# A change to a kernel

A Trainium2 kernel in raw Bass. Each change is traced through the code before it is run; then its result is given, and at the end why.

## The inputs

The reference program's inputs, by name, type and shape:

~~~text
x: float32 [1, 128, 256]
ctx_1024: float32 [1, 12544, 256]
fside_Bx16xSxS2_0: float32 [1, 16, 128, 12544]
mask_BxS2_bf1: bool [1, 12544]
L0_xattn_W_q: float32 [256, 256]
L0_xattn_W_k: float32 [256, 256]
L0_xattn_W_v: float32 [256, 256]
L0_attn_source_embedding: float32 [512, 256]
L0_attn_value_embedding: float32 [512, 256]
L0_attn_Wq: float32 [256, 1024]
L0_attn_bq: float32 [1024]
L0_attn_Wk: float32 [256, 1024]
L0_attn_bk: float32 [1024]
L0_attn_Wv: float32 [256, 1024]
L0_attn_bv: float32 [1024]
L0_attn_Wo: float32 [1024, 256]
L0_attn_bo: float32 [256]
L0_attn_ln_g: float32 [256]
L0_attn_ln_b: float32 [256]
L0_ffn_Wr: float32 [256, 8]
L0_ffn_Wg: float32 [8, 256, 512]
L0_ffn_Wu: float32 [8, 256, 512]
L0_ffn_Wd: float32 [8, 512, 256]
L0_ffn_Sg: float32 [256, 512]
L0_ffn_Su: float32 [256, 512]
L0_ffn_Sd: float32 [512, 256]
L1_xattn_Wq: float32 [256, 256]
L1_xattn_bq: float32 [256]
L1_xattn_Wk: float32 [256, 256]
L1_xattn_bk: float32 [256]
L1_xattn_Wv: float32 [256, 256]
L1_xattn_bv: float32 [256]
L1_xattn_Wo: float32 [256, 256]
L1_xattn_bo: float32 [256]
L1_attn_Win: float32 [256, 256]
L1_attn_bin_: float32 [256]
L1_attn_A_log: float32 [256, 64]
L1_attn_B: float32 [256, 64]
L1_attn_C: float32 [256, 64]
L1_attn_Dp: float32 [256]
L1_attn_dt: float32 [256]
L1_attn_Wout: float32 [256, 256]
L1_attn_bout: float32 [256]
L1_ffn_Wg: float32 [256, 8]
L1_ffn_bg: float32 [8]
L1_ffn_We: float32 [8, 256, 256]
L1_ffn_be: float32 [8, 256]
L2_xattn_Wq: float32 [256, 1024]
L2_xattn_Wk: float32 [256, 1024]
L2_xattn_Wv: float32 [256, 1024]
L2_xattn_Wo: float32 [1024, 256]
L2_attn_Wq: float32 [256, 16, 64]
L2_attn_Wkv_down: float32 [256, 64]
L2_attn_Wk_up: float32 [64, 16, 64]
L2_attn_Wv_up: float32 [64, 16, 64]
L2_attn_Wout: float32 [16, 64, 256]
L2_ffn_router_w: float32 [256, 16]
L2_ffn_router_b: float32 [16]
L2_ffn_w1: float32 [16, 256, 512]
L2_ffn_b1: float32 [16, 512]
L2_ffn_w2: float32 [16, 512, 256]
L2_ffn_b2: float32 [16, 256]
L3_xattn_Wq: float32 [256, 256]
L3_xattn_bq: float32 [256]
L3_xattn_Wk: float32 [256, 256]
L3_xattn_bk: float32 [256]
L3_xattn_Wv: float32 [256, 256]
L3_xattn_bv: float32 [256]
L3_xattn_Wo: float32 [256, 256]
L3_xattn_bo: float32 [256]
L3_attn_Wq: float32 [256, 256]
L3_attn_bq: float32 [256]
L3_attn_Wk: float32 [256, 256]
L3_attn_bk: float32 [256]
L3_attn_Wv: float32 [256, 256]
L3_attn_bv: float32 [256]
L3_attn_Wo: float32 [256, 256]
L3_attn_bo: float32 [256]
L3_ffn_Ws1: float32 [256, 1024]
L3_ffn_bs1: float32 [1024]
L3_ffn_Ws2: float32 [512, 256]
L3_ffn_bs2: float32 [256]
L3_ffn_We1: float32 [12, 256, 1536]
L3_ffn_be1: float32 [12, 1536]
L3_ffn_We2: float32 [12, 768, 256]
L3_ffn_be2: float32 [12, 256]
L3_ffn_Wr: float32 [256, 12]
L3_ffn_br: float32 [12]
~~~

## The kernel

This version passes the check below. Parts that the changes do not touch are left out, as marked.

~~~python
from contextlib import ExitStack, contextmanager
import numpy as np
import concourse.bass as bass
from concourse import mybir
F32 = mybir.dt.float32
BF16 = mybir.dt.bfloat16
U8 = mybir.dt.uint8
I32 = mybir.dt.int32
ALU = mybir.AluOpType
ACT = mybir.ActivationFunctionType
AX = mybir.AxisListType.X
P = 128
D = 256
KT = D // P
SK = 12544
HEADS = 16
CH = SK // P
# ... lines 18 to 33 left out
    def sb(self, name, shape, dt=F32):
        return self.ctx.enter_context(self.nc.sbuf_tensor(f"{self.name}_{name}", list(shape), dt))
# ... lines 36 to 44 left out
        ph = Phase(nc, ctx, name)
# ... lines 46 to 51 left out
def token_norm(nc, ph, com, xnT_ps, busy=18):
    stats, mv, rstd = ph.sb("stats", [P, 6]), ph.sb("mv", [P, 2]), ph.sb("rstd", [P, 1])
    norm_step, root_ready, xn_ready, xnT_in_psum, xnT_ready = (
        ph.sem(s) for s in ("norm_step", "root_ready", "xn_ready", "xnT_in_psum", "xnT_ready"))
# ... lines 56 to 80 left out
TURNS = 4
# ... lines 82 to 86 left out
        self.com, self.at = com, at
# ... lines 88 to 238 left out
        self.nc, self.com, self.a = nc, com, a
# ... lines 240 to 242 left out
        S = ph.sem
# ... lines 244 to 295 left out
def prepare_context(nc, com, a, scr):
    with phase(nc, "prep") as ph:
# ... lines 298 to 314 left out
        turn = ph.ps("turn", [P, TURNS, 512])
# ... lines 316 to 318 left out
        S = ph.sem
# ... lines 320 to 322 left out
        ctx_loaded, turn_in_psum, ctxT_stored = (
# ... lines 324 to 328 left out
        hi_ready, rest_ready, mid_ready, parts_ready = (
            S(s) for s in ("hi_ready", "rest_ready", "mid_ready", "parts_ready"))
        parts_stored = [S(f"parts_stored{i}") for i in range(2)]
        narrow_stored, held = S("narrow_values_stored"), S("held")
# ... lines 333 to 650 left out
def common(nc, ctx):
    class Shared:
        pass
    com, scr = Shared(), Shared()
    def sb(name, shape, dt=F32):
        return ctx.enter_context(nc.sbuf_tensor("all_" + name, shape, dt))
    com.x, com.xn, com.xnT = sb("x", [P, D]), sb("xn", [P, D]), sb("xnT", [P, KT, P])
    com.ident, com.identb = sb("ident", [P, P]), sb("identb", [P, P], BF16)
    com.S, com.mx0 = sb("S", [P, SK]), sb("mx0", [P, GRP])
    com.k_rev = sb("k_rev", [P, KT, P])
    scr.ctxT = nc.dram_tensor("scratch_ctxT", [P, KT, SK], F32).ap()
# ... lines 662 to 669 left out
def head_stream(nc, ph, com, heads, vw, att, v_src, q=None, k_half=None, k_loads=None, bias=None, ring=R, lag=LAG,
# ... lines 671 to 677 left out
    scores_ps = [ph.ps(f"scores{i}", [P, 512]) for i in range(2)] if q is not None or ctxT is not None else None
    out_ps = ph.ps("out", [P, 512])
    tiles = P // vw // 2 if vw < 64 else P // vw if vw < P else 1
    if tiles > 1:
        out_parts, select = ph.sb("out_parts", [P, P]), ph.sb("select", [P, vw])
        parts_ready, summed, cleared = ph.sem("parts_ready"), ph.sem("summed"), ph.sem("cleared")
# ... lines 684 to 686 left out
    S = ph.sem
    scores_full, scores_taken, negmax_ready, max_step = (
        S("scores_full"), S("scores_taken"), S("negmax_ready"), S("max_step"))
    exp_done, turned, weighed, rowsum_taken, out_step, out_taken = (
        S(s) for s in ("exp_done", "turned", "weighed", "rowsum_taken", "out_step", "out_taken"))
# ... lines 692 to 694 left out
    held, held_by_vector = S("held"), S("held_by_vector")
# ... lines 696 to 703 left out
    run.exp_done, run.out_taken, run.scores_full, run.negmax = exp_done, out_taken, scores_full, negmax
# ... lines 705 to 725 left out
    def load_head(sp, k, v, first=False):
# ... lines 727 to 738 left out
    def on_sync(sp):
        sp.sem_inc(scores_taken, 2)
        sp.sem_inc(weighed, ring)
        sp.sem_inc(rowsum_taken, 1)
        sp.sem_inc(out_taken, 1)
# ... lines 744 to 752 left out
    def scores(pe, h, c):
        if k_loads is not None and c % (GRP // 2) == 0:
            j = c // (GRP // 2)
            pe.wait_ge(k_loaded[j], (h + 1) * 16 * n_k)
        for b in (2 * c, 2 * c + 1):
            pe.wait_ge(scores_taken, h * 2 * GRP + b + 1)
            if ctxT is None:
                j, at = b // GRP, b % GRP
                nc.tensor.matmul(scores_ps[b % 2][:, 0:HB], q[:, bass.ds(h * P, P)],
                                 k_half[j][:, at * HB:(at + 1) * HB], start=True, stop=True).then_inc(scores_full, 1)
            else:
                for k in range(KT):
                    last = nc.tensor.matmul(scores_ps[b % 2][:, 0:HB], q_cur[:, k, :],
                                            ctxT[:, k, b * HB:(b + 1) * HB], start=(k == 0), stop=(k == KT - 1))
                last.then_inc(scores_full, 1)
    def turn(pe, h, c):
# ... lines 769 to 775 left out
    def weigh(pe, h, c):
# ... lines 777 to 780 left out
        if c == 0:
            pe.wait_ge(out_taken, h + 1)
# ... lines 783 to 793 left out
        last.then_inc(weighed, 1)
    def sum_tiles(pe, h):
        pe.wait_ge(parts_ready, h + 1)
        nc.tensor.matmul(sum_ps[:, 0:vw], out_parts[:, :], select[:, :], start=True, stop=True).then_inc(summed, 1)
    def tensor_head(pe, h, following):
        for c in range(GRP + lag):
            if c < GRP:
                turn(pe, h, c)
                if following:
                    scores(pe, h + 1, c)
            if c >= lag:
                weigh(pe, h, c - lag)
        if tiles > 1:
            sum_tiles(pe, h)
    def on_tensor(pe, before_scores=lambda pe, h: None):
        if tiles > 1:
            pe.wait_ge(cleared, 1)
        if more_scores:
            before_scores(pe, 0)
            for c in range(GRP):
                if ctx_loaded is not None and c % 2 == 0:
                    pe.wait_ge(ctx_loaded[c // 2], 16)
# ... lines 816 to 821 left out
    def copy_turned(eng, copy, h, c):
        eng.wait_ge(turned, h * GRP + c + 1)
        eng.wait_ge(weighed, h * GRP + c + 1)
# ... lines 825 to 840 left out
    def max_of(dve, h, rowmax_ap=None):
# ... lines 842 to 844 left out
        nc.vector.reduce_max(negmax[:, :], rowmax_ap, AX).then_inc(max_step, 1)
        dve.wait_ge(max_step, h + 1)
        nc.vector.tensor_scalar(negmax[:, :], negmax[:, :], -1.0, None, ALU.mult).then_inc(negmax_ready, 1)
    def leave(dve, h):
        dve.wait_ge(exp_done, h * GRP + GRP)
        nc.vector.reduce_sum(total[:, :], rowsum[:, :], AX).then_inc(rowsum_taken, 1)
# ... lines 851 to 853 left out
        dve.wait_ge(weighed, h * GRP + GRP + ring)
        product = out_ps
        if tiles > 1:
            product = sum_ps
            nc.vector.tensor_copy(out_parts[:, :], out_ps[:, 0:P]).then_inc(parts_ready, 1)
            dve.wait_ge(summed, h + 1)
        nc.vector.tensor_scalar(att[:, bass.ds(h * vw, vw)], product[:, 0:vw], inverse[:, 0:1], None,
                                ALU.mult).then_inc(out_taken, 1)
    def vector_head(dve, h, following):
        for c in range(GRP):
            if by[c] == "v":
                copy_turned(dve, nc.vector.tensor_copy, h, c)
            if following:
                take_scores(dve, h + 1, c)
        if following:
            max_of(dve, h + 1)
        leave(dve, h)
    def on_vector(dve):
        if tiles > 1:
            nc.vector.memset(out_ps[:, 0:P], 0.0)
            nc.vector.reduce_sum(select[:, :], com.ident[:, :].rearrange("p (a e) -> p e a", a=tiles)[:, 0:vw, :],
                                 AX).then_inc(cleared, 1)
# ... lines 876 to 885 left out
        dve.wait_ge(out_taken, heads + 1)
# ... lines 887 to 897 left out
    def on_scalar(act):
        if heads > 1:
            turn = 4
# ... lines 901 to 907 left out
def head_stream_turned(nc, ph, com, att, keys, q, sum_ps):
# ... lines 909 to 915 left out
    out_parts, select = ph.sb("out_parts", [P, P]), ph.sb("select", [P, VW])
    turned_ps = [ph.ps(f"turned{i}", [P, 1024]) for i in range(2)]
    scores_ps = [ph.ps(f"scores{i}", [P, 512]) for i in range(2)]
    out_ps = ph.ps("out", [P, 512])
    nmT_ps = sum_ps[:, 256:512].bitcast(BF16)
    S = ph.sem
    scores_full, scores_taken, nm_step, nm_ready, nmT_in_psum, q_ready = (
        S(s) for s in ("scores_full", "scores_taken", "nm_step", "nm_ready", "nmT_in_psum", "max_in_q"))
    turned_full, exp_done, weighed, parts_ready, summed, out_step, out_taken, cleared, held = (
        S(s) for s in ("turned_full", "exp_done", "weighed", "parts_ready", "summed", "out_step", "out_taken",
                       "cleared", "held"))
# ... lines 927 to 935 left out
    def on_sync(sp):
        sp.sem_inc(scores_taken, 2)
        sp.sem_inc(exp_done, 2)
        sp.sem_inc(weighed, ring)
        sp.sem_inc(parts_ready, 1)
# ... lines 941 to 953 left out
    def scores(pe, h, s, b):
        j, at = b // GRP, b % GRP
        if at == 0:
            pe.wait_ge(k_loaded[s][j], (h // 2 + 1 if isinstance(h, int) else h[0] + 1) * 16 * N_K)
        hh = h if isinstance(h, int) else h[0] * 2 + h[1]
        pe.wait_ge(scores_taken, hh * NB + b + 1)
        nc.tensor.matmul(scores_ps[b % 2][:, 0:HB], q[:, bass.ds(hh * P, P)],
                         kt[s][j][:, at * HB:(at + 1) * HB], start=True, stop=True).then_inc(scores_full, 1)
# ... lines 962 to 969 left out
    def weigh(pe, h, c):
        if c % (GRP // 2) == 0:
            pe.wait_ge(v_loaded[c // (GRP // 2)], h * 16 + 16)
        if c == 0:
            pe.wait_ge(parts_ready, h + 1)
        pe.wait_ge(exp_done, h * GRP + c + 1 + 2)
        for i in range(GC):
            k = c * GC + i
            at = k % tiles * (P // tiles)
            last = nc.tensor.matmul(out_ps[at:at + VW, 0:P], v_half[k // (CH // 2)][:, k % (CH // 2), :],
                                    pT[c % ring][:, i * P:(i + 1) * P], start=(k < tiles), stop=(k >= CH - tiles))
        last.then_inc(weighed, 1)
    def sum_tiles(pe, h):
        pe.wait_ge(parts_ready, h + 2)
        nc.tensor.matmul(sum_ps[:, 0:VW], out_parts[:, :], select[:, :], start=True, stop=True).then_inc(summed, 1)
# ... lines 985 to 1023 left out
    def take_scores(dve, h, b):
        dve.wait_ge(scores_full, h * NB + b + 1)
        nc.vector.reduce_max(rowmax[:, b:b + 1], scores_ps[b % 2][:, 0:HB], AX).then_inc(scores_taken, 1)
    def maxima(dve, h):
        n = 6
        dve.wait_ge(scores_taken, (h + 1) * NB + 2)
        nc.vector.reduce_max(nm[:, :], rowmax[:, :], AX).then_inc(nm_step, 1)
# ... lines 1031 to 1041 left out
    def leave_bank(dve, h):
        dve.wait_ge(weighed, h * GRP + GRP + ring)
        nc.vector.tensor_copy(out_parts[:, :], out_ps[:, 0:P]).then_inc(parts_ready, 1)
    def divide(dve, h):
        dve.wait_ge(summed, h + 1)
        nc.vector.reciprocal(inverse[:, :], sum_ps[:, VW - 1:VW]).then_inc(out_step, 1)
        dve.wait_ge(out_step, h + 1)
        nc.vector.tensor_scalar(att[:, bass.ds(h * 16, 16)], sum_ps[:, 0:16], inverse[:, 0:1], None,
                                ALU.mult).then_inc(out_taken, 1)
    def vector_head(dve, h, following, after, first):
        for c in range(GRP):
            if following:
                for b in range(first_bank[c], first_bank[c] + per_slot[c]):
                    take_scores(dve, h + 1, b)
            if c == 3 and not first:
                divide(dve, h - 1)
        if following:
            maxima(dve, h + 1)
            place_maxima(dve, h + 1)
        if after:
            for b in range(EARLY):
                take_scores(dve, h + 2, b)
        leave_bank(dve, h)
    def on_vector(dve):
        nc.vector.memset(out_ps[:, 0:P], 0.0)
        nc.vector.reduce_sum(select[:, :], com.ident[:, :].rearrange("p (a e) -> p e a", a=tiles)[:, 0:VW, :],
                             AX).then_inc(cleared, 1)
# ... lines 1069 to 1080 left out
        dve.wait_ge(out_taken, HEADS)
    def on_scalar(act):
        turn = 4
        with act.Fori(0, HEADS // turn) as g:
            for c in range(turn * GRP):
                act.wait_ge(turned_full, g * turn * GRP + c + 1)
                act.wait_ge(weighed, g * turn * GRP + c + 1)
# ... lines 1088 to 1091 left out
def l0_cross_attention(nc, com, a, scr, load_next):
    with phase(nc, "l0x") as ph:
        att = ph.sb("att", [P, D])
        attT = ph.sb("attT", [P, KT, P])
# ... lines 1096 to 1099 left out
        last_ps = ph.ps("last", [P, 512])
        wv_loaded, attT_in_psum, attT_ready, y_in_psum, x_ready = (
            ph.sem(s) for s in ("wv_loaded", "attT_in_psum", "attT_ready", "y_in_psum", "x_ready"))
        with nc.Block() as block:
# ... lines 1104 to 1109 left out
            def _(pe):
                run.on_tensor(pe)
                pe.wait_ge(run.out_taken, 2)
                for k in range(KT):
                    last = nc.tensor.transpose(last_ps[:, k * P:(k + 1) * P], att[:, k * P:(k + 1) * P], com.ident[:, :])
                last.then_inc(attT_in_psum, 1)
                pe.wait_ge(attT_ready, 1)
# ... lines 1117 to 1120 left out
                last.then_inc(y_in_psum, 1)
            @block.vector
            def _(dve):
                run.on_vector(dve)
                dve.wait_ge(attT_in_psum, 1)
                nc.vector.tensor_copy(attT[:, :, :].rearrange("p k n -> p (k n)"), last_ps[:, 0:D]).then_inc(attT_ready, 1)
                dve.wait_ge(y_in_psum, 1)
# ... lines 1128 to 1132 left out
def cross_attention_16(nc, com, a, scr, layer, begun, load_next, keys=None):
# ... lines 1134 to 1139 left out
    with phase(nc, n + "x") as ph:
        att = ph.sb("att", [P, D])
        attT = ph.sb("attT", [P, KT, P])
# ... lines 1143 to 1153 left out
        last_ps = ph.ps("last", [P, 512])
# ... lines 1155 to 1169 left out
        att_stored, att_read, att_ready, attT_in_psum, attT_ready, y_in_psum, x_step = (
            ph.sem(s) for s in ("att_stored", "att_read", "att_ready", "attT_in_psum", "attT_ready", "y_in_psum", "x_step"))
        rows_set = ph.sem("rows_set")
        with nc.Block() as block:
            @block.sync
            def _(sp):
# ... lines 1176 to 1179 left out
                if not masked:
                    sp.wait_ge(att_ready, 1)
                    sp.dma_start(scr.att1.rearrange("h t e -> t h e"),
                                 att[:, :].rearrange("t (h e) -> t h e", e=16)).then_inc(att_stored, 16)
                    sp.wait_ge(att_stored, 16)
                    sp.dma_start(att[:, :], scr.att1.rearrange("h (a b) e -> (h a) (b e)", b=16)).then_inc(att_read, 16)
            @block.tensor
            def _(pe):
# ... lines 1188 to 1218 left out
                last.then_inc(attT_in_psum, 1)
                pe.wait_ge(attT_ready, 1)
# ... lines 1221 to 1223 left out
                last.then_inc(y_in_psum, 1)
            @block.vector
            def _(dve):
# ... lines 1227 to 1251 left out
                nc.vector.tensor_tensor(att[:, :], att[:, :], bb["bv"][:, :], ALU.add).then_inc(att_ready, 1)
                dve.wait_ge(attT_in_psum, 1)
                nc.vector.tensor_copy(attT[:, :, :].rearrange("p k n -> p (k n)"), last_ps[:, 0:D]).then_inc(attT_ready, 1)
                nc.vector.tensor_tensor(com.x[:, :], com.x[:, :], bb["bo"][:, :], ALU.add).then_inc(x_step, 1)
                dve.wait_ge(x_step, 1)
                dve.wait_ge(y_in_psum, 1)
# ... lines 1258 to 1273 left out
def l2_cross_attention(nc, com, a, scr, ahead, spare, load_next):
    VW = 64
    W = HEADS * VW
    UNITS = 14
    SLOTS = 4
    def blocks_of(u):
        return 8 if u % 2 == 0 else 6
    def first_of(u):
        return u // 2 * 14 + u % 2 * 8
    def half_of(u):
        return blocks_of(u) // 2 * P
    with phase(nc, "l2x") as ph:
        S = ph.sem
        att = ph.sb("att", [P, W])
        ctx_loaded = ahead.loaded
        wk = ahead.wk
        q_all = ph.sb("q_all", [P, HEADS * P])
        keys = [spare[0][:, 0:512], ph.sb("keys", [P, 512])]
        out_parts = spare[1][:, 0:P]
        select = spare[1][:, P:P + VW]
# ... lines 1294 to 1299 stand in the diff
        ones, inverse = ph.sb("ones", [P, P]), ph.sb("inverse", [P, 1])
# ... lines 1301 to 1307 stand in the diff
            n = int(np.prod(shape))
            v = com.S[:, at[0]:at[0] + n]
            at[0] += n
            return v.rearrange("p (a b) -> p a b", a=shape[0])
        wq = scratch(KT, W)
        at[0] = 0
        wo, attT = scratch(8, D), scratch(8, P)
        def in_memory(u):
            n = first_of(u) * P
            return com.S[:, n:n + blocks_of(u) * P]
# ... lines 1318 to 1324 stand in the diff
        q_cur_ready, wk_cur_ready, keys_full, keys_copied = (
            S(s) for s in ("q_cur_ready", "wk_cur_ready", "keys_full", "keys_copied"))
        scores_full, maxed, stored, shifted, exp_done, weighed, added = (
# ... lines 1328 to 1335 stand in the diff
            @block.sync
            def _(sp):
                def load_values(h, odd, u, first=False):
                    j = (odd * UNITS + u) % SLOTS
                    if not first:
                        hold(sp, held, weighed, h * UNITS + u + 1 - SLOTS)
                    sp.dma_start(values[j][:, 0:blocks_of(u), :],
                                 scr.v["v2"][bass.ds(h, 1), :, first_of(u):first_of(u) + blocks_of(u), :]
                                 .rearrange("a p c e -> (a p) c e")).then_inc(v_loaded[j], 16)
                for odd in range(2):
                    for u in range(UNITS):
                        load_values(odd, odd, u, first=odd == 0 and u < SLOTS)
                with sp.Fori(1, HEADS // 2) as i:
# ... lines 1349 to 1357 stand in the diff
                def take_weights(h, odd):
                    nc.gpsimd.tensor_copy(wk_cur[odd][:, :, :], wk[:, :, bass.ds(h * VW, VW)]).then_inc(wk_cur_ready, 1)
                def take_query(h, odd):
                    nc.gpsimd.tensor_copy(q_cur[odd][:, :], q_all[:, bass.ds(h * P, P)]).then_inc(q_cur_ready, 1)
                def add(h, odd, u):
                    n = blocks_of(u) * P
                    hold(pool, held_by_pool, exp_done, h * UNITS + u + 1)
                    if u == 0:
                        nc.gpsimd.tensor_copy(sums[odd][:, 0:n], in_memory(u)).then_inc(added, 1)
                    else:
                        pool.wait_ge(added, h * UNITS + u)
                        nc.gpsimd.tensor_tensor(sums[odd][:, 0:n], sums[odd][:, 0:n], in_memory(u),
                                                ALU.add).then_inc(added, 1)
                def pool_head(h, odd, more=True, first=False):
                    if more:
                        pool.wait_ge(keys_full, (h + 1) * UNITS)
                        take_weights(h + 2, odd)
                        pool.wait_ge(scores_full, (h + 1) * UNITS)
                        take_query(h + 2, odd)
                    if not first:
                        pool.wait_ge(blocks_summed, h - 1)
                    for u in range(UNITS):
                        add(h, odd, u)
                nc.gpsimd.memset(ones[:, :], 1.0).then_inc(ones_set, 1)
                pool.wait_ge(wk_loaded, 16)
                for h in range(2):
                    take_weights(h, h)
                pool.wait_ge(q_ready, 2)
                for h in range(2):
                    take_query(h, h)
                for h in range(2):
                    pool_head(h, h, first=True)
# ... lines 1390 to 1397 stand in the diff
                    if u == 0:
                        pe.wait_ge(wk_cur_ready, h + 1)
                    if not (first and u < 2):
                        pe.wait_ge(keys_copied, h * UNITS + u - 1)
                    n = half_of(u)
                    for k in range(KT):
                        for half in range(2):
                            c = u % 2 * 1024 + half * n
                            last = nc.tensor.matmul(keys_ps[u % 2][half * VW:(half + 1) * VW, 0:n], wk_cur[odd][:, k, :],
                                                    ahead.piece[u // 2][:, k, c:c + n],
                                                    start=(k == 0), stop=(k == KT - 1))
                    last.then_inc(keys_full, 1)
                def scores(h, odd, u, first=False):
                    if u == 0:
                        pe.wait_ge(q_cur_ready, h + 1)
                    pe.wait_ge(keys_copied, h * UNITS + u + 1)
                    if not (first and u < 2):
                        pe.wait_ge(stored, h * UNITS + u - 1)
                    for i in range(blocks_of(u) // 2):
                        for half in range(2):
                            rows = slice(half * VW, (half + 1) * VW)
                            c = half * 512 + i * P
                            last = nc.tensor.matmul(scores_ps[u % 2][:, c:c + P], keys[u % 2][rows, i * P:(i + 1) * P],
                                                    q_cur[odd][rows, :], start=True, stop=True)
                    last.then_inc(scores_full, 1)
                def weigh(pair, odd, u):
                    h = pair * 2 + odd
                    m = odd * UNITS + u
                    pe.wait_ge(v_loaded[m % SLOTS], (pair * (2 * UNITS // SLOTS) + m // SLOTS + 1) * 16)
                    if u == 0 and not (isinstance(h, int) and h == 0):
                        pe.wait_ge(parts_ready, h)
                    pe.wait_ge(exp_done, h * UNITS + u + 1)
                    for i in range(blocks_of(u)):
                        k = first_of(u) + i
                        row = k % 2 * VW
                        last = nc.tensor.matmul(out_ps[row:row + VW, :], values[m % SLOTS][:, i, :],
                                                com.S[:, k * P:(k + 1) * P], start=(k < 2), stop=(k >= CH - 2))
                    last.then_inc(weighed, 1)
                def turn_top(h):
                    pe.wait_ge(top_ready, h + 1)
                    pe.wait_ge(out_taken, h)
                    nc.tensor.transpose(top_ps, top[:, :], com.ident[:, :]).then_inc(top_turned, 1)
                def spread_largest(h):
                    pe.wait_ge(diagonal_ready, h + 1)
                    nc.tensor.matmul(minus_ps, ones[:, :], diagonal[:, :], start=True, stop=True).then_inc(minus_full, 1)
                def sum_parts(h):
                    pe.wait_ge(parts_ready, h + 1)
# ... lines 1445 to 1454 stand in the diff
                        if u < 2 and not (first or second):
# ... lines 1456 to 1473 stand in the diff
                    for k in range(KT):
                        for half in range(2):
                            last = nc.tensor.matmul(scores_ps[h // 8][half * VW:(half + 1) * VW, h % 8 * P:(h % 8 + 1) * P],
                                                    wq[:, k, h * VW:(h + 1) * VW], com.xnT[:, k, :],
                                                    start=(k == 0), stop=(k == KT - 1))
                    if h % 8 == 7:
                        last.then_inc(q_in_psum, 1)
# ... lines 1481 to 1521 stand in the diff
                    dve.wait_ge(largest_ready, h + 1)
                    nc.vector.tensor_scalar(diagonal[:, :], com.ident[:, :], largest[:, 0:1], -1.0,
                                            ALU.mult, ALU.mult).then_inc(diagonal_ready, 1)
                def shift(h, u):
                    if u == 0:
                        dve.wait_ge(minus_ready, h + 1)
                    dve.wait_ge(stored, h * UNITS + u + 1)
                    part = in_memory(u).rearrange("p (b t) -> p b t", t=P)
                    nc.vector.tensor_tensor(part, part, minus[:, :].unsqueeze(1).to_broadcast([P, blocks_of(u), P]),
                                            ALU.add).then_inc(shifted, 1)
                def leave_parts(h):
                    dve.wait_ge(weighed, (h + 1) * UNITS)
                    nc.vector.tensor_copy(out_parts[:, :], out_ps).then_inc(parts_ready, 1)
                def sum_of(h, odd):
# ... lines 1536 to 1542 stand in the diff
                    nc.vector.tensor_scalar(att[:, bass.ds(h * VW, VW)], sum_ps, inverse[:, 0:1], None,
                                            ALU.mult).then_inc(out_taken, 1)
                def vector_head(h, odd, first=False, second=False, last=False):
                    if not first:
                        take_largest(h - 1)
                    for u in range(UNITS):
                        if not last:
                            take_max(h, u)
                        if not first:
                            if u == 0:
                                shift(h - 1, 0)
                                if not second:
                                    leave_parts(h - 2)
                                shift(h - 1, 1)
                                if not second:
                                    sum_of(h - 2, odd)
                            elif u + 1 < UNITS:
# ... lines 1560 to 1567 stand in the diff
                                     AX).then_inc(cleared, 1)
                for i in range(2):
                    dve.wait_ge(q_in_psum, i + 1)
                    nc.vector.tensor_scalar(q_all[:, i * 1024:(i + 1) * 1024], scores_ps[i][:, :], 0.125, None,
                                            ALU.mult).then_inc(q_ready, 1)
                nc.vector.sem_inc(out_taken, 1)
                vector_head(0, 0, first=True)
                vector_head(1, 1, second=True)
# ... lines 1576 to 1587 stand in the diff
            @block.scalar
            def _(act):
                def copy_keys(h, u, first=False):
                    act.wait_ge(keys_full, h * UNITS + u + 1)
                    if not (first and u < 2):
                        act.wait_ge(scores_full, h * UNITS + u - 1)
                    n = half_of(u)
                    nc.scalar.copy(keys[u % 2][:, 0:n], keys_ps[u % 2][:, 0:n]).then_inc(keys_copied, 1)
                def store_scores(h, u, first=False):
                    act.wait_ge(maxed, h * UNITS + u + 1)
                    if not first:
                        act.wait_ge(weighed, (h - 1) * UNITS + u + 1)
                        act.wait_ge(added, (h - 1) * UNITS + u + 1)
                    nc.scalar.copy(in_memory(u).rearrange("p (a n) -> p a n", a=2),
                                   by_halves(scores_ps[u % 2][:, :], u)).then_inc(stored, 1)
# ... lines 1603 to 1610 left out
                def scalar_head(h, first=False, second=False, last=False, before_last=False):
                    for u in range(UNITS):
                        if u == 0:
                            if not (first or second):
                                exponential(h - 2, UNITS - 1)
                            if not first:
                                store_scores(h - 1, UNITS - 2, first=second)
# ... lines 1618 to 1646 left out
def gate_steps(nc, ph, com, E, top, eps=0.0, tau=None):
# ... lines 1648 to 1690 left out
    def __init__(self, nc, ph, com, at, name, E, router, ups, down, router_bias=None, up_bias=None, down_bias=None, shared=None):
# ... lines 1692 to 1743 left out
def experts(nc, com, a, name, begun, top, hid, act_func, act_at, lin_at=None, U=1, T=4, eps=0.0, tau=None,
# ... lines 1745 to 1751 left out
    with phase(nc, name) as ph:
        S = ph.sem
# ... lines 1754 to 1761 left out
        out_ps = [ph.ps(f"out{i}", [P, 512]) for i in range(2)]
        misc_ps = ph.ps("misc", [P, 512])
# ... lines 1764 to 1779 left out
        small_loaded, held = begun.small_loaded, S("held")
# ... lines 1781 to 1789 left out
        with nc.Block() as block:
# ... lines 1791 to 1832 left out
            def _(pe):
# ... lines 1834 to 1863 left out
                if down_bias is not None:
                    pe.wait_ge(gates_ready, 1)
                    nc.tensor.transpose(misc_ps[0:E, 0:P], gates[:, :], com.ident[:, :]).then_inc(gatesT_in_psum, 1)
# ... lines 1867 to 1913 left out
            def accumulate(dve, m, o, last_unit, gate):
# ... lines 1915 to 1917 left out
                if gate is None:
                    nc.vector.tensor_tensor(acc[:, :], out_ps[o][:, 0:D], acc[:, :], ALU.add).then_inc(acc_done, 1)
# ... lines 1920 to 1923 left out
            def _(dve):
# ... lines 1925 to 1932 left out
                if up_bias is not None:
# ... lines 1934 to 1936 left out
                    nc.vector.tensor_copy(biasT[:, :], out_ps[0][:, 0:n_rows]).then_inc(bias_ready, 1)
# ... lines 1938 to 1942 left out
                with dve.Fori(0, E // EU) as g:
                    def weighed(j):
# ... lines 1945 to 1977 left out
def l1_experts(nc, com, a, begun, load_next):
    E, OT = a["L1_ffn_We"].shape[0], a["L1_ffn_We"].shape[1] // P
    with phase(nc, "l1f") as ph:
        S = ph.sem
# ... lines 1982 to 1986 left out
        misc_ps = ph.ps("misc", [P, 512])
# ... lines 1988 to 1994 left out
        with nc.Block() as block:
# ... lines 1996 to 1999 left out
            def _(pe):
# ... lines 2001 to 2027 left out
                nc.tensor.transpose(misc_ps[0:E, 0:P], gates[:, :], com.ident[:, :]).then_inc(gatesT_in_psum, 1)
# ... lines 2029 to 2055 left out
class FewKeys:
    def __init__(self, nc, ph, com, keys, width, qm, kT, v, mask):
        self.nc, self.ph, self.com, self.keys, self.width = nc, ph, com, keys, width
# ... lines 2059 to 2063 left out
        S = ph.sem
# ... lines 2065 to 2070 left out
        self.attT = ph.sb("attT", [P, HEADS * width // P, P])
        if not self.wide:
            self.att = ph.sb("att", [P, HEADS * width])
# ... lines 2074 to 2077 left out
    def on_tensor(self, pe):
        nc = self.nc
        def scores(r):
            if r >= 2:
                pe.wait_ge(self.masked, r - 1)
            for j in range(self.per):
                h = r * self.per + j
                last = nc.tensor.matmul(self.s_ps[r % 2][:, j * self.keys:(j + 1) * self.keys], self.qm[:, h, :],
                                        self.kT[:, h // self.tile_heads, :], start=True, stop=True)
            last.then_inc(self.scores_full, 1)
        def turn(r):
# ... lines 2089 to 2095 left out
        def weigh(r):
# ... lines 2097 to 2125 left out
        pe.wait_ge(self.attT_ready, 2 if self.wide else 1)
    def on_vector(self, dve):
        nc, per, keys = self.nc, self.per, self.keys
        steps = 0
        def maximum(r):
# ... lines 2131 to 2137 left out
            nc.vector.reduce_max(self.big[:, cols], self.e[r][:, :].rearrange("p (h s) -> p h s", h=per),
                                 AX).then_inc(self.max_step, 1)
            dve.wait_ge(self.max_step, 2 * r + 1)
            nc.vector.tensor_scalar(self.big[:, cols], self.big[:, cols], -1.0, None, ALU.mult).then_inc(self.max_step, 1)
        def normalise(r):
            cols = slice(r * per, (r + 1) * per)
            dve.wait_ge(self.exp_done, r + 1)
            nc.vector.reciprocal(self.total[:, cols], self.total[:, cols]).then_inc(self.inverse_ready, 1)
            dve.wait_ge(self.inverse_ready, r + 1)
# ... lines 2147 to 2153 left out
        if self.wide:
            for i in range(2):
                dve.wait_ge(self.out_full, self.rounds // 2 * (i + 1))
                nc.vector.tensor_copy(self.attT[:, i * 4:(i + 1) * 4, :].rearrange("p t n -> p (t n)"),
                                      self.o_ps[i][:, :]).then_inc(self.attT_ready, 1)
        else:
            dve.wait_ge(self.out_full, self.rounds)
            nc.vector.tensor_copy(self.att[:, :], self.o_ps[0][:, 0:HEADS * self.width]).then_inc(self.att_ready, 1)
            dve.wait_ge(self.att_turned, 1)
            nc.vector.tensor_copy(self.attT[:, :, :].rearrange("p t n -> p (t n)"),
                                  self.o_ps[1][:, 0:D]).then_inc(self.attT_ready, 1)
# ... lines 2165 to 2196 left out
        S = ph.sem
# ... lines 2198 to 2271 left out
def l2_attention(nc, com, a, begun, load_next):
    W, LD = 64, a["L2_attn_Wkv_down"].shape[1]
    AW = HEADS * W
    NT = AW // P
    with phase(nc, "l2a") as ph:
        S = ph.sem
        wq, wd, wk, wv, loaded = begun.wq, begun.wd, begun.wk, begun.wv, begun.loaded
        wo = ph.sb("wo", [P, NT, D])
# ... lines 2280 to 2287 left out
        wo_loaded, rows_made, mask_made, latent_full, latT_ready, q_full, k_full, v_full = (
# ... lines 2289 to 2368 left out
        S = ph.sem
# ... lines 2370 to 2473 left out
def l0_attention(nc, com, a, begun, load_next):
    W = 64
    VW = W + 1
    AW = HEADS * W
    NT, ST = AW // P, a["L0_attn_source_embedding"].shape[0] // P
    TILES = ST + 1
    Q = ST
    with phase(nc, "l0a") as ph:
        S = ph.sem
# ... lines 2483 to 2485 left out
        wo = ph.sb("wo", [P, NT, D])
# ... lines 2487 to 2494 left out
        over, att = ph.sb("over", [P, NT, 2, 1]), ph.sb("att", [P, AW])
        probs = [feature[:, i, :] for i in range(4)]
        attT = feature[:, 4, :].rearrange("p (t n) -> p t n", n=P)
        pair = [ph.ps(f"pair{i}", [P, 1024]) for i in range(4)]
# ... lines 2499 to 2501 left out
        scores_ps = pair[0:2]
        out_ps, y_ps = [halves[2][0], halves[3][0]], halves[3][1]
# ... lines 2504 to 2515 left out
        ones_set, scores_full, exp_done, out_full, over_ready, out_taken, att_turned, attT_ready = (
            S(s) for s in ("ones_set", "scores_full", "exp_done", "out_full", "over_ready", "out_taken", "att_turned",
                           "attT_ready"))
        with nc.Block() as block:
# ... lines 2520 to 2529 left out
            def _(pe):
# ... lines 2531 to 2575 left out
                def scores(r):
                    if r >= 2:
                        pe.wait_ge(exp_done, r - 1)
                    for s in range(ST):
                        last = nc.tensor.matmul(scores_ps[r % 2][:, s * 2 * P:(s + 1) * 2 * P], kT[:, r, s * P:(s + 1) * P],
                                                qm[:, 2 * r:2 * r + 2, :].rearrange("p h n -> p (h n)"),
                                                start=True, stop=True)
                    last.then_inc(scores_full, 1)
                def weigh(r):
                    pe.wait_ge(exp_done, r + 1)
                    if r >= 2:
                        pe.wait_ge(out_taken, r - 1)
                    for j in range(2):
                        h = 2 * r + j
                        for s in range(ST):
                            last = nc.tensor.matmul(out_ps[r % 2][:, j * VW:(j + 1) * VW],
                                                    probs[r % 4][:, (2 * s + j) * P:(2 * s + j + 1) * P],
                                                    v[:, s, h * VW:(h + 1) * VW], start=(s == 0), stop=(s == ST - 1))
                    last.then_inc(out_full, 1)
# ... lines 2595 to 2642 left out
            def _(dve):
                def shift(i):
                    m = "q" if i == Q else "k"
                    dve.wait_ge(w_loaded[m], 32)
                    for half in range(2):
                        c = slice(half * 512, (half + 1) * 512)
                        dve.wait_ge(product_full, 2 * i + half + 1)
                        nc.vector.tensor_tensor(feature[:, i, c], product_ps[i % 2][half][:, :], bias[m][:, c],
                                                ALU.add).then_inc(z_ready, 1)
                    dve.wait_ge(z_ready, 2 * (i + 1))
                    if i >= 2:
                        dve.wait_ge(squares_summed, i - 1)
                    nc.vector.tensor_scalar(low[i % 2][:, :], feature[:, i, :], 0.0, None, ALU.min).then_inc(low_ready, 1)
# ... lines 2656 to 2747 left out
        com, scr = common(nc, ctx)
# ... lines 2749 to 2815 left out
~~~

## The check

Each version is built for the chip and then run in the instruction-level simulator with its race detector on. The run must end, and the outputs must be finite and agree with the reference within bounds. A version can fail by a data race, a semaphore race, a deadlock, NaN or inf, wrong values, a read of memory that it has not written, or a refusal by the build. The simulator fills memory that was never written with NaN and refuses most reads of bytes that still belong to an earlier tile.

## Change 1, to the kernel above

~~~diff
--- before.py
+++ after.py
@@ -1294,6 +1294,7 @@
         wk_cur = [spare[1][:, n:n + P].rearrange("p (k e) -> p k e", k=KT) for n in (2 * P, 3 * P)]
         q_cur = [ph.sb(f"q_cur{i}", [P, P]) for i in range(2)]
         values = [ph.sb(f"values{j}", [P, 8, VW]) for j in range(SLOTS)]
+        top_of_first, top_of_last = (ph.sb(f"top_of_{n}", [P, P]) for n in ("first", "last"))
         tops, top = ph.sb("tops", [P, 1024]), ph.sb("top", [P, P])
         sums, sum_of_blocks = [ph.sb(f"sums{i}", [P, 1024]) for i in range(2)], ph.sb("sum_of_blocks", [P, P])
         largest, diagonal, minus = ph.sb("largest", [P, 1]), ph.sb("diagonal", [P, P]), ph.sb("minus", [P, P])
@@ -1301,7 +1302,7 @@
         scores_ps = [ph.ps(f"scores{i}", [P, 1024]) for i in range(2)]
         keys_ps = [ph.ps(f"key_bank{i}", [P, 512]) for i in range(2)]
         out_bank, misc = ph.ps("out", [P, 512]), ph.ps("misc", [P, 512])
-        out_ps = out_bank[:, 0:P]
+        out_ps, last_total_ps = out_bank[:, 0:P], keys_ps[1][:, 0:1]
         top_ps, minus_ps, sum_ps, total_ps = (misc[:, n:n + w] for n, w in ((0, P), (P, P), (2 * P, VW), (3 * P, 1)))
         at = [0]
         def scratch(*shape):
@@ -1318,7 +1319,7 @@
         def by_halves(ap, u):
             return ap.rearrange("p (a n) -> p a n", a=2)[:, :, 0:half_of(u)]
         norm_vector, norm_scalar, norm_tensor = token_norm(
-            nc, ph, com, keys_ps[0][:, 0:D].rearrange("p (k n) -> p k n", k=KT))
+            nc, ph, com, misc[:, 0:D].rearrange("p (k n) -> p k n", k=KT), busy=0)
         wq_loaded, wk_loaded = ahead.wq_loaded, ahead.wk_loaded
         q_in_psum, q_ready, cleared, ones_set = S("q_in_psum"), S("q_ready"), S("cleared"), S("ones_set")
         v_loaded = [S(f"v_loaded{j}") for j in range(SLOTS)]
@@ -1328,8 +1329,8 @@
             S(s) for s in ("scores_full", "maxed", "stored", "shifted", "exp_done", "weighed", "added"))
         top_ready, top_turned, largest_ready, diagonal_ready, minus_full, minus_ready = (
             S(s) for s in ("top_ready", "top_turned", "largest_ready", "diagonal_ready", "minus_full", "minus_ready"))
-        parts_ready, blocks_summed, summed, inverse_ready, out_taken, held, held_by_pool = (
-            S(s) for s in ("parts_ready", "blocks_summed", "summed", "inverse_ready", "out_taken", "held", "held_by_pool"))
+        parts_ready, blocks_summed, summed, inverse_ready, out_taken, held, held_by_pool, folded = (
+            S(s) for s in ("parts_ready", "blocks_summed", "summed", "inverse_ready", "out_taken", "held", "held_by_pool", "folded"))
         wo_loaded, attT_in_psum, attT_ready, y_in_psum, x_ready = (
             S(s) for s in ("wo_loaded", "attT_in_psum", "attT_ready", "y_in_psum", "x_ready"))
         with nc.Block() as block:
@@ -1349,9 +1350,9 @@
                     for odd in range(2):
                         for u in range(UNITS):
                             load_values(i * 2 + odd, odd, u)
-                sp.wait_ge(weighed, HEADS * UNITS - 4)
+                sp.wait_ge(added, HEADS * UNITS - 10)
+                sp.dma_start(wo, a["L2_xattn_Wo"].rearrange("(k p) n -> p k n", p=P)).then_inc(wo_loaded, 16)
                 sp.wait_ge(added, HEADS * UNITS - 4)
-                sp.dma_start(wo, a["L2_xattn_Wo"].rearrange("(k p) n -> p k n", p=P)).then_inc(wo_loaded, 16)
                 load_next(sp)
             @block.gpsimd
             def _(pool):
@@ -1390,8 +1391,7 @@
                 with pool.Fori(1, HEADS // 2 - 1) as i:
                     for odd in range(2):
                         pool_head(i * 2 + odd, odd)
-                for odd in range(2):
-                    pool_head(HEADS - 2 + odd, odd, more=False)
+                pool_head(HEADS - 2, 0, more=False)
             @block.tensor
             def _(pe):
                 def key_product(h, odd, u, first=False):
@@ -1445,10 +1445,40 @@
                     nc.tensor.matmul(sum_ps, out_parts[:, :], select[:, :], start=True, stop=True)
                     pe.wait_ge(blocks_summed, h + 1)
                     nc.tensor.matmul(total_ps, sum_of_blocks[:, :], ones[:, 0:1], start=True, stop=True).then_inc(summed, 1)
+                def weigh_last(u):
+                    weigh(HEADS // 2 - 1, 1, u)
+                    for i in range(blocks_of(u)):
+                        k = first_of(u) + i
+                        last = nc.tensor.matmul(last_total_ps, com.S[:, k * P:(k + 1) * P], ones[:, 0:1],
+                                                start=(k == 0), stop=(k == CH - 1))
+                    last.then_inc(added, 1)
+                def sum_last():
+                    pe.wait_ge(parts_ready, HEADS)
+                    pe.wait_ge(out_taken, HEADS)
+                    nc.tensor.matmul(sum_ps, out_parts[:, :], select[:, :], start=True, stop=True).then_inc(summed, 1)
                 def tensor_head(pair, odd, first=False, second=False, last=False):
                     h = pair * 2 + odd
                     if last:
+                        weigh(pair - 1, 0, UNITS - 2)
                         turn_top(h - 1)
+                        weigh(pair - 1, 0, UNITS - 1)
+                        spread_largest(h - 1)
+                        for u in range(UNITS):
+                            weigh_last(u)
+                            if u == 4:
+                                sum_parts(h - 2)
+                            if u == 6:
+                                for e in range(7):
+                                    turn = nc.tensor.transpose(scores_ps[0][:, e * P:(e + 1) * P],
+                                                               att[:, e * P:(e + 1) * P], com.ident[:, :])
+                                turn.then_inc(attT_in_psum, 1)
+                            if u == 10:
+                                pe.wait_ge(attT_ready, 1)
+                                pe.wait_ge(wo_loaded, 16)
+                                for e in range(7):
+                                    nc.tensor.matmul(keys_ps[0][:, 0:D], attT[:, e, :], wo[:, e, :],
+                                                     start=(e == 0), stop=False)
+                        return
                     for u in range(UNITS):
                         if u == 1 and not first:
                             spread_largest(h - 1)
@@ -1456,18 +1486,21 @@
                             weigh(pair - 1, odd, u + UNITS - 2)
                         elif u >= 2 and not first:
                             weigh(pair - 1 + odd, 1 - odd, u - 2)
-                        if not last:
-                            if u + 1 < UNITS:
-                                if first and u % 2 == 1:
-                                    pe.wait_ge(ctx_loaded[(u + 1) // 2], 16)
+                        if u + 1 < UNITS:
+                            if first and u % 2 == 1:
+                                pe.wait_ge(ctx_loaded[(u + 1) // 2], 16)
+                            if not (first and u == 0):
                                 key_product(h, odd, u + 1, first)
-                            elif second is not None:
-                                key_product(h + 1, 1 - odd, 0)
-                            if u == 0 and not first:
-                                turn_top(h - 1)
-                            scores(h, odd, u, first)
+                        elif second is not None:
+                            key_product(h + 1, 1 - odd, 0)
+                        if u == 0 and not first:
+                            turn_top(h - 1)
+                        scores(h, odd, u, first)
                         if u == 3 and not (first or second):
                             sum_parts(h - 2)
+                pe.wait_ge(ctx_loaded[0], 16)
+                key_product(0, 0, 0, first=True)
+                key_product(0, 0, 1, first=True)
                 norm_tensor(pe)
                 pe.wait_ge(wq_loaded, 16)
                 for h in range(HEADS):
@@ -1481,41 +1514,42 @@
                 pe.wait_ge(cleared, 1)
                 pe.wait_ge(ones_set, 1)
                 pe.wait_ge(q_ready, 2)
-                pe.wait_ge(ctx_loaded[0], 16)
-                key_product(0, 0, 0, first=True)
                 tensor_head(0, 0, first=True)
                 tensor_head(0, 1, second=True)
-                with pe.Fori(1, HEADS // 2 - 1) as i:
-                    tensor_head(i, 0)
-                    tensor_head(i, 1)
+                with pe.Fori(0, 2) as i:
+                    for n in range(3):
+                        tensor_head(i * 3 + (n + 1), 0)
+                        tensor_head(i * 3 + (n + 1), 1)
                 tensor_head(HEADS // 2 - 1, 0)
                 tensor_head(HEADS // 2 - 1, 1, second=None)
                 tensor_head(HEADS // 2, 0, last=True)
-                for u in range(UNITS - 2, UNITS):
-                    weigh(HEADS // 2 - 1, 1, u)
-                sum_parts(HEADS - 1)
+                sum_last()
                 pe.wait_ge(out_taken, HEADS + 1)
-                for e in range(8):
-                    last = nc.tensor.transpose(scores_ps[0][:, e * P:(e + 1) * P], att[:, e * P:(e + 1) * P], com.ident[:, :])
-                last.then_inc(attT_in_psum, 1)
-                pe.wait_ge(attT_ready, 1)
-                pe.wait_ge(wo_loaded, 16)
-                for e in range(8):
-                    last = nc.tensor.matmul(keys_ps[0][:, 0:D], attT[:, e, :], wo[:, e, :], start=(e == 0), stop=(e == 7))
-                last.then_inc(y_in_psum, 1)
+                nc.tensor.transpose(scores_ps[1][:, 0:P], att[:, 7 * P:8 * P], com.ident[:, :]).then_inc(attT_in_psum, 1)
+                pe.wait_ge(attT_ready, 2)
+                nc.tensor.matmul(keys_ps[0][:, 0:D], attT[:, 7, :], wo[:, 7, :], start=False, stop=True).then_inc(y_in_psum, 1)
             @block.vector
             def _(dve):
                 def take_max(h, u):
                     dve.wait_ge(scores_full, h * UNITS + u + 1)
                     if u == 0:
                         nc.vector.tensor_copy(tops[:, :], scores_ps[0][:, :]).then_inc(maxed, 1)
+                    elif u == UNITS - 1:
+                        nc.vector.tensor_reduce(top_of_last[:, :], by_halves(scores_ps[1][:, :], u)
+                                                .rearrange("p a (b t) -> p t a b", t=P),
+                                                mybir.AxisListType.XY, ALU.max).then_inc(maxed, 1)
                     else:
                         dve.wait_ge(maxed, h * UNITS + u)
                         nc.vector.tensor_tensor(by_halves(tops[:, :], u), by_halves(scores_ps[u % 2][:, :], u),
                                                 by_halves(tops[:, :], u), ALU.max).then_inc(maxed, 1)
                 def top_of_blocks(h):
+                    dve.wait_ge(maxed, (h + 1) * UNITS - 1)
+                    nc.vector.reduce_max(top_of_first[:, :], tops[:, :].rearrange("p (b t) -> p t b", t=P),
+                                         AX).then_inc(folded, 1)
+                def top_of_head(h):
+                    dve.wait_ge(folded, h + 1)
                     dve.wait_ge(maxed, (h + 1) * UNITS)
-                    nc.vector.reduce_max(top[:, :], tops[:, :].rearrange("p (b t) -> p t b", t=P), AX).then_inc(top_ready, 1)
+                    nc.vector.tensor_tensor(top[:, :], top_of_first[:, :], top_of_last[:, :], ALU.max).then_inc(top_ready, 1)
                 def take_largest(h):
                     dve.wait_ge(top_turned, h + 1)
                     nc.vector.reduce_max(largest[:, :], top_ps, AX).then_inc(largest_ready, 1)
@@ -1536,7 +1570,7 @@
                     dve.wait_ge(added, (h + 1) * UNITS)
                     nc.vector.reduce_sum(sum_of_blocks[:, :], sums[odd][:, :].rearrange("p (b t) -> p t b", t=P),
                                          AX).then_inc(blocks_summed, 1)
-                def divide(h):
+                def divide(h, total_ps=total_ps):
                     dve.wait_ge(summed, h + 1)
                     nc.vector.reciprocal(inverse[:, :], total_ps).then_inc(inverse_ready, 1)
                     dve.wait_ge(inverse_ready, h + 1)
@@ -1560,8 +1594,12 @@
                                 shift(h - 1, u + 1)
                             if u == 3 and not second:
                                 divide(h - 2)
+                            if u == UNITS - 2 and not last:
+                                top_of_blocks(h)
+                        elif u == UNITS - 2:
+                            top_of_blocks(h)
                     if not last:
-                        top_of_blocks(h)
+                        top_of_head(h)
                 norm_vector(dve)
                 nc.vector.memset(out_ps, 0.0)
                 nc.vector.reduce_sum(select[:, :], com.ident[:, :].rearrange("p (a e) -> p e a", a=2),
@@ -1576,12 +1614,22 @@
                 with dve.Fori(1, HEADS // 2) as i:
                     vector_head(i * 2, 0)
                     vector_head(i * 2 + 1, 1)
-                vector_head(HEADS, 0, last=True)
+                take_largest(HEADS - 1)
+                leave_parts(HEADS - 2)
+                for u in range(4):
+                    shift(HEADS - 1, u)
+                sum_of(HEADS - 2, 0)
+                divide(HEADS - 2)
+                for u in range(4, UNITS):
+                    shift(HEADS - 1, u)
+                dve.wait_ge(attT_in_psum, 1)
+                nc.vector.tensor_copy(attT[:, 0:7, :].rearrange("p a b -> p (a b)"),
+                                      scores_ps[0][:, 0:7 * P]).then_inc(attT_ready, 1)
                 leave_parts(HEADS - 1)
-                sum_of(HEADS - 1, 1)
-                divide(HEADS - 1)
-                dve.wait_ge(attT_in_psum, 1)
-                nc.vector.tensor_copy(attT.rearrange("p a b -> p (a b)"), scores_ps[0][:, :]).then_inc(attT_ready, 1)
+                dve.wait_ge(added, HEADS * UNITS)
+                divide(HEADS - 1, last_total_ps)
+                dve.wait_ge(attT_in_psum, 2)
+                nc.vector.tensor_copy(attT[:, 7, :], scores_ps[1][:, 0:P]).then_inc(attT_ready, 1)
                 dve.wait_ge(y_in_psum, 1)
                 nc.vector.tensor_tensor(com.x[:, :], keys_ps[0][:, 0:D], com.x[:, :], ALU.add).then_inc(x_ready, 1)
                 dve.wait_ge(x_ready, 1)
~~~

### Trace

1. Hunks in order.
 - New SBUF `top_of_first`, `top_of_last`, [P, P] F32 each.
 - `last_total_ps = keys_ps[1][:, 0:1]`.
 - `token_norm` gets `misc[:, 0:D]` and `busy=0`.
 - New semaphore `folded`.
 - SP: the `wo` load now waits `added` >= 214 only; `load_next` waits `added` >= 220.
 - Pool: head 15 is no longer summed.
 - PE: new `weigh_last`, `sum_last`, and a special body for `last=True`.
 - PE start: the key products for units 0 and 1 move before the norm.
 - PE loop: `Fori(0, 2)` with three pairs inside.
 - PE tail: seven transposes and seven products run early, the eighth at the end.
 - Vector: unit 13 has its own reduce into `top_of_last`; `top_of_blocks` and `top_of_head` are split; `divide` takes a total.
 - Vector tail: `vector_head(HEADS, 0, last=True)` is replaced by an explicit list.

2. Maxima. For u = 13, `half_of` is 6 // 2 * 128 = 384, so `by_halves(scores_ps[1])` is [P, 2, 384]. It splits into p t a b with b = 3 and reduces over XY to [P, 128]. `tops` holds units 0 to 12. `top_of_blocks` waits `maxed` >= 14h + 13, which the copy and 12 folds of this head reach. `top_of_head` waits `folded` >= h + 1 and `maxed` >= 14(h + 1). Both inputs are written before the read. Vector reads one PSUM tensor here, which is legal. In the loop `top_of_blocks` is called once per head: at u = 12 `if u == UNITS - 2 and not last` holds for heads after the first, and the outer `elif u == UNITS - 2` serves head 0. This closes.

3. Start. `key_product(0, 0, 0)` writes `keys_ps[0]`, and the norm now uses `misc`, so there is no overlap. Unit 1 uses `ahead.piece[0]`, covered by `pe.wait_ge(ctx_loaded[0], 16)`. `tensor_head(0, 0, first=True)` skips the product at u = 0 through `if not (first and u == 0)`, so `keys_full` is still counted once per unit. `wk_cur_ready` comes from Pool after `wk_loaded` and needs nothing from PE. This closes.

4. PE loop. `i * 3 + (n + 1)` gives pairs 1, 2, 3 and then 4, 5, 6, the same six as `Fori(1, 7)`. This closes.

5. `wo` and `attT` in `com.S`. `wo` takes columns 0 to 2047 and `attT` 2048 to 3071, so blocks 0 to 23, units 0 to 3. `added` >= 214 = 15 * 14 + 4 means units 0 to 3 of head 15 are weighed and totalled, if Pool's 210 increments come first. The PE increment follows the weigh matmuls, and the Trainium skill's tensor page says matmuls complete in program order.

6. Are Pool's 210 increments ordered before PE's first one on `added`? `store_scores(15, 13)` waits `added` >= 14 * 14 + 14 = 210. `weigh_last(0)` waits `exp_done` >= 211. If Scalar issues `exponential(15, 0)` after `store_scores(15, 13)`, the two are ordered. If before, Vector's `dve.wait_ge(added, 210)` in `sum_of(14, 0)` can be met by a PE increment. The order is in Scalar lines left out, so this stays a possible semaphore race, not a finding.

7. PSUM in the tail. `keys_ps[0]` accumulates y while `keys_ps[1]` accumulates the total: two banks, so `start` in one does not clear the other. Both banks were last read by `copy_keys(15, 12)` and `(15, 13)`, and `scores(15, 13)` waited `keys_copied` >= 224. Transposes 0 to 6 read `att` columns 0 to 895, heads 0 to 13. `turn_top(15)` waited `out_taken` >= 15, which is the initial increment plus the divides of heads 0 to 13. This closes.

8. Waits of the last body on PE, with pair = 8 and h = 16. The order is `weigh(7, 0, 12)`, `turn_top(15)`, `weigh(7, 0, 13)`, `spread_largest(15)`, then for each u `weigh_last(u)` first and only afterwards `if u == 4: sum_parts(h - 2)`. `weigh_last(u)` calls `weigh(7, 1, u)`, which has `pe.wait_ge(exp_done, h * UNITS + u + 1)` with h = 15: 211, 212, 213, 214, and 215 for u = 4. The wait `parts_ready` >= 15 at u = 0 is met by `leave_parts(14)`, which needs `weighed` >= 210, already issued by PE. The entry is sound.

9. The Vector tail against that. Its order is `take_largest(15)`, `leave_parts(14)`, `for u in range(4): shift(HEADS - 1, u)`, `sum_of(14, 0)`, `divide(14)`, then `for u in range(4, UNITS)`. The first loop gives shifts 0, 1, 2, 3, so `shifted` reaches 214. `divide(14)` has `dve.wait_ge(summed, h + 1)`, so `summed` >= 15.

10. How many `summed` increments exist by then? `sum_parts(h - 2)` is called at u = 3 for heads 2 to 15, giving totals for heads 0 to 13, 14 increments. The fifteenth comes only from `sum_parts(14)` in the last body, after `weigh_last(4)`. Can another instruction supply it? `sum_last` also increments `summed`, but it comes later still on PE. No.

11. Can `weigh_last(4)` pass without `shift(15, 4)`? It needs `exp_done` = 215, the fifth exponential of head 15. Every printed consumer, Pool's `add` included, reads `exp_done` as `h * UNITS + u + 1`, one per unit with no initial surplus. The body of `exponential` is left out, but it consumes what `shift` writes in place in `in_memory(u)` and signals through `shifted`. An exponential of unit 4 before its shift would be wrong in every head. So the fifth exponential waits for `shifted` = 215, from `shift(15, 4)`, which stands behind `divide(14)` on Vector.

12. The cycle: PE `weigh_last(4)` waits for Scalar's exponential (15, 4). That waits for Vector's `shift(15, 4)`, queued behind `divide(14)`, which waits for PE's `sum_parts(14)`, queued behind `weigh_last(4)`. The Trainium skill's PSUM page gives Vector and Scalar strict FIFO queues, and its tensor page lets PE pull only weight loads ahead, so no engine steps past its wait.

13. Did the former order have this cycle? In `vector_head` at u = 3, `shift(h - 1, 4)` precedes `divide(h - 2)`, and PE reached `sum_parts` after weighing only unit 1. The old pairing had slack; the new one is short by one unit (shifts up to 3, weigh up to 4).

14. Weighing. The cycle is independent of timing and is met in the last head. The doubt about `added` in step 6 is only possible and depends on unseen lines, though it would arise slightly earlier. The new SBUF is 1024 bytes per partition, which is small. The forecast is a hang: PE stops at `exp_done` 215 and Vector at `summed` 15.

Verdict before the run: it deadlocks (chance of passing: 4 in 100).

### Result

The version deadlocked.

~~~text
DeadlockException: Deadlock detected!
simulate(): machine quiescent with 62 timeline(s) still parked — deadlock:
  core 0 I-10755: parked on SemWait { wait: SyncWait { sync_type: semaphore, id: 144, ant_name: Some("l2x_exp_done"), wait_mode: sem_ge_imm, wait_value: Some(215), wait_reg: None }, receive_overhead_ns: 29 }
  core 0 I-11399: parked on SemWait { wait: SyncWait { sync_type: semaphore, id: 155, ant_name: Some("l2x_summed"), wait_mode: sem_ge_imm, wait_value: Some(15), wait_reg: None }, receive_overhead_ns: 7 }
[cut]
~~~

## Trying a fix

Step 12 already found this cycle. `l2x_exp_done` at 215 is the wait of `weigh_last(4)`, and `l2x_summed` at 15 is that of `divide(14)`. The list is cut. `sum_parts(14)` must precede `weigh_last(4)`; one PE line does that and keeps Vector's order.

~~~diff
--- before.py
+++ after.py
@@ -1466,5 +1466,5 @@
                         for u in range(UNITS):
                             weigh_last(u)
-                            if u == 4:
+                            if u == 3:
                                 sum_parts(h - 2)
                             if u == 6:
~~~

After `weigh_last(3)` the tensor engine needs `parts_ready` and `blocks_summed` at 15. Vector gives both after shifts 0 to 3, which the four weighings need anyway, and Pool's 210 additions need no later unit. `divide(14)` then frees `shift(15, 4)`. The waits at u = 6 and u = 10 also close. The risk is step 6's mixed count on `added`; it is safe if Scalar stores before its first exponential of head 15, which is likely. Chance of passing: 80 in 100.

The patched version passed the check.

The run confirms that the cycle is gone; the patched version was not run on a chip. The patch cures the fault and keeps the change. PE now waits for `blocks_summed` one unit earlier. "must precede" is too strong: `range(5)` and `range(5, UNITS)` on Vector would do. `parts_ready` comes before shift 0, and the u = 6 block has no wait of its own. The order on Scalar that the try called likely is in lines left out, so the printed code does not show it.

## Why change 1 failed

What an engine waits for must not stand, on another engine's queue, behind a wait that needs the first engine's own later work. The rule comes from the code's waits; the Trainium skill's PSUM page adds strict FIFO on Vector and Scalar. Before the change, `shift(h - 1, u + 1)` at u = 3 preceded `divide(h - 2)`, and PE needed only unit 1 before `sum_parts`. A chip would hang too (not run).

The trace in hindsight. Steps 8 to 12 decided it, and they hold. Step 11 rested on the left-out body of `exponential`; the parked wait supports its reading. Step 6 left open a semaphore race on `added`. The patched version keeps those PE and Pool increments and the wait in `sum_of`, and the race detector accepted it, so for the check that doubt is settled. Step 7 did not ask what orders the u = 6 transposes into `scores_ps[0]` after the last `store_scores` read; the patched version has the same lines and passed.

To carry over. When the last trip of a pipelined loop is written out by hand on two engines, compare, at each cross-engine wait, how many units the producer has released with how many the other engine consumes before its own signal; here four were released and five consumed.
